# A change to a kernel

A Trainium2 kernel in raw Bass. Each change is traced through the code before it is run; then its result is given, and at the end why.

## The inputs

From the reference program:

~~~python
kernel_name = 'mk_prb_d2_jaxref_r8_09b2d6'
~~~

The reference program's inputs, by name, type and shape:

~~~text
L0_attn_x: float32 [8, 512, 128]
L0_attn_norm_w: float32 [128]
L0_attn_Wq: float32 [128, 128]
L0_attn_Wk: float32 [128, 128]
L0_attn_Wv: float32 [128, 128]
L0_attn_Wqf: float32 [8, 16]
L0_attn_Wkf: float32 [8, 16]
L0_attn_Wout: float32 [256, 128]
L0_ffn_w1_w: float32 [512, 128]
L0_ffn_w1_s: float32 [512]
L0_ffn_w2_w: float32 [512, 128]
L0_ffn_w2_s: float32 [512]
L0_ffn_h1_w: float32 [512, 512]
L0_ffn_h1_s: float32 [512]
L0_ffn_h2_w: float32 [512, 512]
L0_ffn_h2_s: float32 [512]
L0_ffn_w3_w: float32 [128, 512]
L0_ffn_w3_s: float32 [128]
L1_attn_Wq: float32 [128, 128]
L1_attn_bq: float32 [128]
L1_attn_Wk: float32 [128, 128]
L1_attn_bk: float32 [128]
L1_attn_Wv: float32 [128, 128]
L1_attn_bv: float32 [128]
L1_attn_Wo: float32 [128, 128]
L1_attn_bo: float32 [128]
L1_attn_ln_gamma: float32 [128]
L1_attn_ln_beta: float32 [128]
L1_ffn_Wg: float32 [8, 128]
L1_ffn_W1: float32 [8, 128, 512]
L1_ffn_b1: float32 [8, 512]
L1_ffn_W2: float32 [8, 512, 128]
L1_ffn_b2: float32 [8, 128]
~~~

## The kernel

This version passes the check below. Parts that the changes do not touch are left out, as marked.

~~~python
from contextlib import ExitStack
import math
import concourse.bass as bass
from concourse import mybir
F32 = mybir.dt.float32
F32R = mybir.dt.float32r
BF16 = mybir.dt.bfloat16
I32 = mybir.dt.int32
U32 = mybir.dt.uint32
ALU = mybir.AluOpType
ACT = mybir.ActivationFunctionType
AX_X = mybir.AxisListType.X
P = 128
NB, T = 8, 512
FIRST, LAST = 0, NB - 1
NT = T // P
H, D = 16, 8
G, HG = 4, 4
ROWS = 32
FC = 4
E = 8
WIN = 64
WQ = P + WIN
LIN, CAUSAL, SLIDE = range(3)
# ... lines 25 to 27 left out
SCALE = float(D) ** -0.5
TRI_AT = {0: 0, 1: 512, 3: 896, 2: 1024}
TRI_N = {j: T - P * j for j in range(NT)}
PROBS = 1280
SLIDE_AT = {j: WQ * j for j in range(NT)}
# ... lines 33 to 40 stand in the diff
STRIDE = NB * T + P
TILES = NB * T // P + E - 1
AFTER = E * STRIDE
REGION = AFTER + P * E
NOWHERE = 1 << 16
XB, OB, WB = 8, 4, 4
def tri_units(tag):
    return [f"{tag}{u}" for p in range(H // 2) for u in (f"{2 * p}a", f"{2 * p}b", f"{2 * p + 1}a", f"{2 * p + 1}b", f"_{p}")]
def slide_units(tag):
    return [f"{tag}{h}{u}" for h in range(H) for u in "ab"]
GROUP = 10
# ... lines 52 to 58 stand in the diff
    return BEHIND + min(len(SMAX_UNITS) - BEHIND, 5 * (n + 1) // 6)
LIN_WEIGH, LIN_TURN = {16: 0, 26: 1, 36: 2}, {23: 0, 33: 1}
CAUSAL_WEIGH, CAUSAL_TURN = {16: 0, 26: 1, 36: 2}, {23: 0, 33: 1}
SLIDE_WEIGH, SLIDE_TURN = {12: 0, 20: 1, 30: 2}, {17: 0, 25: 1}
def linear_order(before):
    def linear(m):
# ... lines 65 to 74 stand in the diff
            m += 1
    for n in range(BEHIND):
        units += [SMAX_UNITS[n]] + linear(m)
# ... lines 78 to 80 left out
def causal_order(before):
    units, s = [], BEHIND
# ... lines 83 to 94 left out
    units = []
# ... lines 96 to 107 left out
def dense_order(this, after):
    units = ["h1_0"] if after else []
# ... lines 110 to 113 left out
    units += [f"cols{SLIDE}"] if this else []
    units += ["h2_0"] if after else []
    units += ["mixed_first"] if this else []
# ... lines 117 to 122 stand in the diff
    for n in range(PAIRS):
        units += [CMAX_UNITS[n]] + (["gatesT"] if n == 7 else [])
# ... lines 125 to 128 left out
PARTS = {"opening": (False, False, True), "first": (False, True, True), "steady": (True, True, True), "last": (True, True, False),
# ... lines 130 to 146 left out
SHAPES = {
# ... lines 148 to 157 left out
def build(nc, dram, out):
    with ExitStack() as ctx:
# ... lines 160 to 165 left out
        norm_w, gamma, beta, bq1, bk1 = (sb(n + "_s", [P, 1]) for n in ("norm_w", "gamma", "beta", "bq1", "bk1"))
        w1T, w2T = sb("w1T_s", [P, T]), sb("w2T_s", [P, T])
        h1T, h2T, w3T = sb("h1T_s", [P, FC, T]), sb("h2T_s", [P, FC, T]), sb("w3T_s", [P, FC, P])
        s1, s2, sh1, sh2 = (sb(n + "_s", [P, FC]) for n in ("s1", "s2", "sh1", "sh2"))
        bv1, bo1 = (sb(n + "_s", [P, P]) for n in ("bv1", "bo1"))
        wq1, wk1, wv1, wo1 = (sb(n + "_s", [P, P]) for n in ("wq1", "wk1", "wv1", "wo1"))
# ... lines 172 to 179 left out
        x_in, xa, xs, xn, hrow = (sb(n, [P, NT, P]) for n in ("x_in", "xa", "xs", "xn", "hrow"))
        xnT, hT = sb("xnT_s", [P, T]), sb("hT_s", [P, T])
        bn, mv, pw, rs = sb("bn", [P, NT, 6]), sb("mv", [P, NT, 2]), sb("pw", [P, 2, NT]), sb("rs", [P, 2, NT])
        Q2, K2b = sb("Q2", [P, G, T], F32R), sb("K2", [P, H, T], F32R)
# ... lines 184 to 205 left out
            Q1, QM, K1 = sb("Q1", [P, G, T], F32R, early), sb("QM", [P, G, T], F32R, early), sb("K1", [P, H, T], F32R, early)
        W1, W2 = sb("W1_s", [P, E, T]), sb("W2_s", [P, E, FC, P])
        w_in, w_out = sb("w_in", [P, WB, T]), sb("w_out", [P, WB, T])
        hidden_a, hidden_b = ([probs[:, n + c // 2, LOW + T * (c % 2):LOW + T * (c % 2 + 1)] for c in range(FC)] for n in (0, 2))
        hidden_c = [probs[:, 2 + c // 3, T * (c % 3):T * (c % 3 + 1)] for c in range(FC)]
        spare = sb("spare", [P, T // 2])
        masked = [x.bitcast(BF16)[:, T * n:T * (n + 1)]
# ... lines 213 to 217 left out
        tile_xT = late[:, XB * ROW + OB * P:XB * ROW + (OB + 2) * P].rearrange("p (n c) -> p n c", c=P)
        tile_b1 = late[:, XB * ROW + (OB + 2) * P:XB * ROW + (OB + 2) * P + WB * FC].rearrange("p (n c) -> p n c", c=FC)
# ... lines 220 to 230 stand in the diff
            "cleared": 0, "slots_set": 0, "keys1_cleared": 0, "keys2_cleared": 0, "setup_pe": 0, "setup_dve": 0, "setup_done": 0,
            "x_loaded": 16, "stored": 16, "xa_ready": 1, "y_init": 1,
# ... lines 233 to 244 stand in the diff
        for n in range(XB):
            counts[f"tile_loaded{n}"] = 0
# ... lines 247 to 250 left out
        S = {name: ctx.enter_context(nc.semaphore(name)) for name in counts}
        def due(name, sequence, count):
            (b, ahead), each = sequence, counts[name]
            return b * each + (ahead * each + count)
        def in_bank(run, unit):
            part, b = run
# ... lines 257 to 262 left out
        def full_sem(run, unit):
            return S[f"full{PLACE[run[0]][unit][0]}"]
        def taken_sem(run, unit):
            return S[f"taken{PLACE[run[0]][unit][0]}"]
        def full_at(run, unit):
            return in_bank(run, unit) + 1
        def taken_at(run, unit):
            return in_bank(run, unit) + 1
        def bank_of(run, unit):
            return bank[PLACE[run[0]][unit][0]]
# ... lines 273 to 281 left out
        x_v = dram["x"].rearrange("b (t p) d -> b p t d", p=P)
        out_v = out.rearrange("b (t p) d -> b p t d", p=P)
# ... lines 284 to 289 stand in the diff
            setup_loads = [(wqfT, dram["wqfT"]), (wkfT, dram["wkfT"]), (wqT, dram["wqT"]), (blocks, dram["blocks"]), (ident[:, :], dram["ident"])]
            for dst, src in setup_loads:
                sp.dma_start(dst, src).then_inc(S["setup_weights"], 16)
            first_loads = [(wq[:, :], dram["wq"]), (wk[:, :], dram["wk"]), (wv[:, :], dram["wv"]), (norm_w[:, :], dram["norm_w"]),
                           (w1T[:, :], dram["w1T"]), (w2T[:, :], dram["w2T"]), (s1[:, :], dram["s1"]), (s2[:, :], dram["s2"]),
                           (causal_f, dram["causal_neg"]), (slide_f, dram["slide_neg"])]
            for dst, src in first_loads:
# ... lines 297 to 309 stand in the diff
                for s in slots:
# ... lines 311 to 317 stand in the diff
                else:
                    sp.dma_start(to[:, :, :].bitcast(F32), scratch[name].rearrange("(g i) r t -> (i r) g t", i=HG)).then_inc(S[f"slots_{name}"], 16)
# ... lines 320 to 328 stand in the diff
            def place_max(run, unit, mrow, to, sem):
                sp.wait_ge(taken_sem(run, unit), taken_at(run, unit))
                for i in range(HG):
                    row = ROWS * i + 3 * D
                    sp.dma_start(to[row:row + 1, :, :].rearrange("p g (n t) -> p (g n) t", t=P).bitcast(F32),
                                 mrow[G * NT * i:G * NT * (i + 1), :].bitcast(F32)).then_inc(S[sem], 16)
            def store(run, result_of):
                sp.wait_ge(taken_sem(run, "mixed_causal"), taken_at(run, "mixed_causal"))
                sp.sem_inc(S["unread"], 1)
                sp.dma_start(out_v[result_of], y[:, :, :]).then_inc(S["stored"], 16)
            def load_x(after_norm_of, which):
                sp.wait_ge(S["xa_ready"], due("xa_ready", after_norm_of, 1))
                sp.sem_inc(S["unread"], 1)
                sp.wait_ge(S["xn1"], due("xn1", after_norm_of, 1))
                sp.sem_inc(S["unread"], 1)
                sp.wait_ge(S["hrow1"], due("hrow1", after_norm_of, 1))
                sp.sem_inc(S["unread"], 1)
                sp.dma_start(x_in[:, :, :], x_v[which]).then_inc(S["x_loaded"], 16)
            def body(run, before, this, after):
                part, b = run
# ... lines 349 to 352 left out
                if after:
                    for name in ("q1", "k1", "qm1"):
                        split_and_send(run, (b, 1), name)
# ... lines 356 to 359 left out
                if after:
                    if this:
                        sp.wait_ge(taken_sem(run, SLIDE_UNITS[-1]), taken_at(run, SLIDE_UNITS[-1]))
# ... lines 363 to 381 stand in the diff
                place_max(("tail", NB), "causal_max", mrow_c, Q2, "placed_c")
# ... lines 383 to 388 stand in the diff
            def load_tiles():
                sp.wait_ge(S["lists_ready"], 1)
                sp.wait_ge(S["rows_sent"], due("rows_sent", (LAST, 0), NT * K2 * 16))
                sp.wait_ge(S["pads_sent"], 16 * K2 * E)
                sp.wait_ge(S["after_sent"], 16 * K2 * E)
                for i in range(K2 * TILES):
                    if i >= XB:
                        sp.wait_ge(S[f"tile_added{(i - XB) % OB}"], 16 * ((i - XB) // OB + 1))
                    row = sp.value_load(list_r[0:1, i:i + 1], min_val=0, max_val=K2 * REGION - P)
                    sp.dma_start(tile_rows[:, i % XB, :], sorted_rows[bass.ds(row, P), :]).then_inc(S[f"tile_loaded{i % XB}"], 16)
# ... lines 399 to 414 left out
        def _(pe):
            def to_bank(run, unit):
                free = in_bank(run, unit)
                if not isinstance(free, int) or free > 0:
                    pe.wait_ge(taken_sem(run, unit), free)
                return bank_of(run, unit)
            def wait_taken(run, unit):
                pe.wait_ge(taken_sem(run, unit), taken_at(run, unit))
            def turn(run, unit, tile, rows=P):
                to = to_bank(run, unit)
                for t in range(NT):
                    mm = pe.transpose(to[0:rows, t * P:(t + 1) * P], tile(t), ident[:, :])
# ... lines 427 to 429 left out
            def project_rows(run, unit, x, w, n=P):
                to = to_bank(run, unit)
                for t in range(NT):
                    mm = pe.matmul(to[:, t * n:(t + 1) * n], x[:, t * P:(t + 1) * P], w, start=True, stop=True)
                mm.then_inc(full_sem(run, unit), 1)
            def dense(run, unit, w, src, c, parts=range(FC)):
                to = bank_of(run, unit) if parts[0] else to_bank(run, unit)
                for k in parts:
                    mm = pe.matmul(to[:, :], w[:, k, c * P:(c + 1) * P], src[k], start=(k == 0), stop=(k == FC - 1))
                if parts[-1] == FC - 1:
                    mm.then_inc(full_sem(run, unit), 1)
            def scores_into(run, unit, parts):
                to = to_bank(run, unit)
                for at, left, right in parts:
                    mm = pe.matmul(to[:, at:at + right.shape[1]], left, right, start=True, stop=True, skip_group_check=True)
# ... lines 445 to 447 left out
            def slide_max(run, n):
                h, parts = n // 2, []
                for j in (2 * (n % 2), 2 * (n % 2) + 1):
                    first = 0 if j == 0 else P * j - WIN
                    parts.append((WQ * (j % 2), q_part(Q1, h, P * j, P), K1[:, h, first:P * (j + 1)]))
                scores_into(run, SMAX_UNITS[n], parts)
            def causal_max(run, n):
                def part(h, j, at):
# ... lines 456 to 463 left out
            def tri_scores(run, units, keys, buf, n):
                def part(h, j, at):
# ... lines 466 to 478 left out
            def weigh(sequence, kind, g, other=None):
# ... lines 480 to 483 left out
                else:
                    pe.wait_ge(S[f"masked{kind}"], due(f"masked{kind}", sequence, 2 * g + 2))
                if g:
                    pe.wait_ge(S[f"heads_copied{kind}"], due(f"heads_copied{kind}", sequence, g))
                elif other:
                    pe.wait_ge(S[f"heads_copied{other[0]}"], due(f"heads_copied{other[0]}", other[1], G))
                starts, widths, head = (SLIDE_AT, SLIDE_N, NT * WQ) if kind == SLIDE else (TRI_AT, TRI_N, PROBS)
                for j in range(NT):
                    for i in range(HG):
                        at = head * (i % 2) + starts[j]
                        mm = pe.matmul(heads[ROWS * i:ROWS * i + D + 1, P * j:P * j + widths[j]],
                                       V[:, j, HG * g + i, :], slot_of(kind, 2 * g + i // 2)[:, at:at + widths[j]],
                                       start=(j == 0), stop=(j == NT - 1), skip_group_check=True)
                mm.then_inc(S[f"heads_out{kind}"], 1)
            def turn_heads(run, sequence, kind, g):
                pe.wait_ge(S[f"heads_copied{kind}"], due(f"heads_copied{kind}", sequence, g + 1))
                turn(run, f"rows{kind}_{g}", lambda t: ot[:, g % 2, t * P:(t + 1) * P])
            def turn_attn(run, kind):
                wait_taken(run, f"rows{kind}_{G - 1}")
                turn(run, f"cols{kind}", lambda t: attn[:, t, :])
            def turn_max(run, unit, mx, last):
                wait_taken(run, last)
                pe.transpose(to_bank(run, unit)[:, 0:P], mx[:, :], ident[:, :]).then_inc(full_sem(run, unit), 1)
            def mix_causal(run):
                wait_taken(run, f"cols{CAUSAL}")
                to = to_bank(run, "mixed_causal")
                for t in range(NT):
                    o = to[:, t * P:(t + 1) * P]
                    pe.matmul(o, gatesT[:, t * P:(t + 1) * P], b2[:, :], start=True, stop=False)
                    mm = pe.matmul(o, attnT[:, CAUSAL, t * P:(t + 1) * P], wo1[:, :], start=False, stop=True)
                mm.then_inc(full_sem(run, "mixed_causal"), 1)
            def mix_first(run):
                for kind in (LIN, SLIDE):
                    wait_taken(run, f"cols{kind}")
                to = to_bank(run, "mixed_first")
                for t in range(NT):
# ... lines 520 to 532 stand in the diff
                width = (NT + 1) * K2 * E
                pe.matmul(to[:, 0:width], before_p[:, :], picks[:, :, :].rearrange("p t n -> p (t n)"), start=True, stop=False, skip_group_check=True)
                for t in range(NT):
                    at = (t + 1) * K2 * E
                    mm = pe.matmul(to[:, at:width].rearrange("p (t n) -> p t n", n=K2 * E), ones[:, :],
                                   picks[:, t, :].unsqueeze(1).to_broadcast([P, NT - t, K2 * E]), start=False, stop=t == NT - 1, skip_group_check=True)
                mm.then_inc(full_sem(run, "prefix"), 1)
# ... lines 540 to 542 left out
            def linear_stage(run, before):
                _, b = run
                now, previous = (b, 0), (b, -1)
                def linear(m):
                    tri_scores(run, LIN_UNITS, K1, QM, m)
                    if m in LIN_WEIGH:
                        weigh(now, LIN, LIN_WEIGH[m], (SLIDE, previous) if before else None)
                    if m in LIN_TURN:
                        turn_heads(run, now, LIN, LIN_TURN[m])
                pe.wait_ge(S["slots_k1"], due("slots_k1", now, PLACED))
                pe.wait_ge(S["slots_qm1"], due("slots_qm1", now, 16))
                for m in range(LEAD):
# ... lines 555 to 573 stand in the diff
                        linear(m)
                        m += 1
                pe.wait_ge(S["slots_q1"], due("slots_q1", now, 16))
                for n in range(BEHIND):
                    slide_max(run, n)
                    linear(m)
# ... lines 580 to 582 left out
            def causal_stage(run, before):
                _, b = run
                now, previous = (b, 0), (b, -1)
                if before:
                    pe.wait_ge(S["placed_c"], due("placed_c", previous, PLACED))
# ... lines 588 to 646 left out
            def dense_stage(run, this, after):
# ... lines 648 to 680 left out
                if this:
# ... lines 682 to 686 left out
                    project(run, "k2", wk1[:, :], hT[:, :])
                    project(run, "q2", wq1[:, :], hT[:, :])
                    if after:
                        dense(run, "h2_2", h2T, hidden_b, 2, range(3, FC))
                    pe.wait_ge(S["xn2"], due("xn2", now, 1))
                    turn(run, "xnT2", lambda t: xn[:, t, :])
# ... lines 693 to 703 stand in the diff
                        turn_gates(run, previous)
                turn_max(run, "causal_max", mx_c, CMAX_UNITS[-1])
                pe.wait_ge(S["placed_c"], due("placed_c", previous, PLACED))
                for n in range(PAIRS):
                    tri_scores(run, CAUSAL_UNITS, K2b, Q2, n)
# ... lines 709 to 720 left out
            def tile_in(i):
# ... lines 722 to 725 left out
                for c in range(FC):
                    mm = pe.matmul(tile_hidden_bank(i)[:, c * P:(c + 1) * P], w_in[:, i % WB, c * P:(c + 1) * P], tile_xT[:, i % 2, :], start=True, stop=True)
                mm.then_inc(S["tile_hidden_full"], 1)
            def tile_back(i):
# ... lines 730 to 732 left out
                for c in range(FC):
                    mm = pe.matmul(tile_out_bank(i), tile_hidden[i % 2][:, c * P:(c + 1) * P], w_out[:, i % WB, c * P:(c + 1) * P],
                                   start=c == 0, stop=c == FC - 1)
                mm.then_inc(S["tile_out_full"], 1)
# ... lines 737 to 776 left out
        def _(act):
            def evacuate(run, unit, to, func, scale=1.0, bias=0.0):
                act.wait_ge(full_sem(run, unit), full_at(run, unit))
                return act.activation(to, bank_of(run, unit)[:, :], func, scale=scale, bias=bias)
            def split_hi(run, sequence, name, bias=0.0):
                evacuate(run, name, parts_of[name][0], ACT.Identity, bias=bias).then_inc(S[f"hi_{name}"], 1)
            def probs_from(run, unit, to, func, scale, bias, n=512):
                act.wait_ge(full_sem(run, unit), full_at(run, unit))
# ... lines 785 to 787 left out
                return act.activation(to, bank, func, scale=scale, bias=bias).then_inc(taken_sem(run, unit), 1)
            def pair_slot(sequence, kind, p, other=None):
                if p >= SLOTS:
                    act.wait_ge(S[f"heads_out{kind}"], due(f"heads_out{kind}", sequence, (p - SLOTS) // 2 + 1))
# ... lines 792 to 794 left out
            def tri_unit(run, units, slot, n, func, scale, bias):
                half, u = n % 5 // 2, n % 5
                if u == 4:
                    to = slot.rearrange("p (h n) -> p h n", h=2)[:, :, 1024:PROBS]
                else:
                    to = slot[:, PROBS * half + 512 * (u % 2):PROBS * half + 512 * (u % 2 + 1)]
# ... lines 801 to 804 left out
            def gelu(run, unit, to, scale):
                evacuate(run, unit, to, ACT.Gelu, scale=scale).then_inc(taken_sem(run, unit), 1)
            def linear_stage(run, before):
                now = (run[1], 0)
                for n in range(PAIRS):
                    p = n // 5
                    if n == 10:
# ... lines 812 to 819 stand in the diff
                        act.activation(table[:, :], half_neg[:, 0:1], ACT.Exp)
                copy_heads(now, 2)
            def causal_stage(run, before):
# ... lines 823 to 835 left out
            def slide_stage(run, before, this, after):
# ... lines 837 to 839 left out
                for n in range(len(SLIDE_UNITS)):
# ... lines 841 to 845 left out
                    if n == 4 and after:
                        evacuate(run, "hT1", hT[:, :], ACT.Identity, scale=norm_w[:, 0:1]).then_inc(taken_sem(run, "hT1"), 1)
# ... lines 848 to 852 left out
                    if n == 14 and after:
                        for c in range(FC):
                            evacuate(run, f"gate{c}", hidden_a[c], ACT.Silu, scale=s1[:, c:c + 1]).then_inc(taken_sem(run, f"gate{c}"), 1)
            def dense_stage(run, this, after):
                part, b = run
                now = (b, 0)
                if after:
                    if not this:
                        act.wait_ge(S["later_weights"], 16 * LATER_LOADS)
                    for c in range(FC):
                        gelu(run, f"h1_{c}", hidden_b[c], sh1[:, c:c + 1])
                    if this:
                        act.wait_ge(S["heads_out2"], due("heads_out2", now, G))
                    for c in range(2):
                        gelu(run, f"h2_{c}", hidden_c[c], sh2[:, c:c + 1])
                if this:
# ... lines 869 to 876 stand in the diff
                    last = act.activation(tile_hidden[i % 2][:, c * P:(c + 1) * P], tile_hidden_bank(i)[:, c * P:(c + 1) * P], ACT.Gelu,
                                          bias=tile_b1[:, i % WB, c:c + 1])
                last.then_inc(S["tile_gelu"], 1)
# ... lines 880 to 883 left out
                act.activation(tile_out[:, i % OB, :], tile_out_bank(i), ACT.Identity, scale=tile_rows[:, i % XB, P:P + 1]).then_inc(S["tile_weighed"], 1)
            later_loads = [(sh1[:, :], dram["sh1"]), (h1T[:, :, :], dram["h1T"].rearrange("(c p) n -> p c n", p=P)),
# ... lines 886 to 898 stand in the diff
            dense_stage(("opening", -1), False, True)
            linear_stage(("first", FIRST), False)
            causal_stage(("first", FIRST), False)
            slide_stage(("first", FIRST), *PARTS["first"])
            dense_stage(("first", FIRST), True, True)
            with act.Fori(1, LAST) as b:
# ... lines 905 to 919 left out
        def _(pool):
            def mask_tri(run, sequence, kind, units, p):
                pair = slot_of(kind, p).rearrange("p (h n) -> p h n", h=2)
                last_unit = units[5 * p + 4]
                pool.wait_ge(taken_sem(run, last_unit), taken_at(run, last_unit))
                pool.sem_inc(S["unread"], 1)
# ... lines 926 to 930 left out
                pool.affine_select(out=last, in_=last, compare_op=ALU.is_ge, fill=0.0, base=0,
                                   pattern=[[0, 2], [1, P]], channel_multiplier=-1).then_inc(S[f"masked{kind}"], 1)
            def mask_slide(run, p):
                last_unit = SLIDE_UNITS[4 * p + 3]
                pool.wait_ge(taken_sem(run, last_unit), taken_at(run, last_unit))
                pool.sem_inc(S["unread"], 1)
                tiles = slot_of(SLIDE, p)[:, 0:2 * NT * WQ].rearrange("p (n c) -> p n c", c=WQ)
# ... lines 938 to 948 left out
                pool.tensor_tensor(xa[:, :, :], x_in[:, :, :], xn[:, :, :], ALU.add).then_inc(S["xa_ready"], 1)
            def fill_rows(now):
                pool.wait_ge(S["xn2"], due("xn2", now, 1))
                pool.sem_inc(S["unread"], 1)
                if now[0] is not FIRST:
                    pool.wait_ge(S["rows_sent"], due("rows_sent", now, 0))
                pool.sem_inc(S["unread"], 1)
# ... lines 956 to 958 left out
                pool.sem_inc(S["unread"], 1)
                pool.tensor_scalar(token[:, :], token[:, :], float(T), None, ALU.add).then_inc(S["token_laps"], 1)
# ... lines 961 to 964 left out
                    pool.sem_inc(S["unread"], 1)
                    pool.wait_ge(S["placed"], due("placed", now, 1))
                    pool.sem_inc(S["unread"], 1)
# ... lines 968 to 1003 left out
                pool.sem_inc(S["unread"], 1)
                if before:
                    pool.wait_ge(S["stored"], due("stored", now, 0))
                pool.sem_inc(S["unread"], 1)
# ... lines 1008 to 1037 left out
            pool.memset(K1[:, H // 2:H, :].bitcast(F32), 0.0).then_inc(S["keys1_cleared"], 1)
# ... lines 1039 to 1041 left out
            pool.memset(causal_neg[:, 0:T - P], 0.0)
            pool.memset(half_neg[:, :], -0.5).then_inc(S["cleared"], 1)
            pool.wait_ge(S["setup_done"], 1)
            power((0, 0), 1)
            add_input((0, 0))
            pool.memset(K2b[:, :, :].bitcast(F32), 0.0).then_inc(S["keys2_cleared"], 1)
# ... lines 1048 to 1053 stand in the diff
                body(("steady", b), *PARTS["steady"])
            body(("last", LAST), *PARTS["last"])
            for n in range(NT * K2):
                send_row((LAST, 0), n)
            send_pads()
            for p in range(H // 2):
                mask_tri(("tail", NB), (LAST, 0), CAUSAL, CAUSAL_UNITS, p)
# ... lines 1061 to 1063 left out
        def _(dve):
# ... lines 1065 to 1067 left out
            def stats(sequence, nth, src, eps_inner):
# ... lines 1069 to 1071 left out
                dve.sem_inc(S["unread"], 1)
# ... lines 1073 to 1090 left out
            def split_lo(run, sequence, name, bias=None):
                high, low = parts_of[name]
# ... lines 1093 to 1101 left out
            def row_max(run, unit, mx, heads_and_tiles):
                dve.wait_ge(full_sem(run, unit), full_at(run, unit))
                dve.sem_inc(S["unread"], 1)
                beside = masked[PLACE[run[0]][unit][0]]
                for h, j, at, mask in heads_and_tiles:
                    n = mask.shape[1]
                    to = (h % HG) * G * NT + (h // HG) * NT + j
# ... lines 1109 to 1118 left out
            def causal_max(run, n):
                def part(h, j, at):
# ... lines 1121 to 1134 left out
            def divide_rows(run, sequence, kind, g):
# ... lines 1136 to 1143 left out
                to = attn[:, :, HG * D * g:HG * D * (g + 1)].rearrange("p t (i d) -> p t i d", d=D)
# ... lines 1145 to 1149 left out
                dve.sem_inc(S["unread"], 1)
# ... lines 1151 to 1170 left out
            def place_rows(run, now):
                wide = by_expert(place[:, :, :])
                dve.wait_ge(full_sem(run, "prefix"), full_at(run, "prefix"))
                prefix = bank_of(run, "prefix")[:, 0:(NT + 1) * K2 * E].rearrange("p (t n) -> p t n", t=NT + 1)
                lap("choice_laps", now, 6, dve.tensor_tensor(place[:, :, :], prefix[:, 0:NT, :], base[:, :].unsqueeze(1).to_broadcast([P, NT, K2 * E]), ALU.add))
                dve.tensor_tensor(base[:, :], prefix[:, NT, :], base[:, :], ALU.add).then_inc(taken_sem(run, "prefix"), 1)
                lap("choice_laps", now, 7, dve.tensor_tensor(place[:, :, :], place[:, :, :], picks[:, 0:NT, :], ALU.mult))
                dve.wait_ge(S["rows_filled"], due("rows_filled", now, 2))
                dve.sem_inc(S["unread"], 1)
# ... lines 1180 to 1185 left out
                dve.sem_inc(S["unread"], 1)
# ... lines 1187 to 1191 left out
                dve.sem_inc(S["unread"], 1)
# ... lines 1193 to 1195 left out
                dve.wait_ge(taken_sem(run, "prefix"), taken_at(run, "prefix"))
                dve.tensor_scalar(pad_i[:, :], base[:, :], lane[:, 0:1], None, ALU.add).then_inc(S["pads_counted"], 1)
            def list_tiles():
# ... lines 1199 to 1208 left out
                n_rows, steps, tile_no, more, tiles, befores, starts, ends, jumps, done, expert, row = views
# ... lines 1210 to 1234 left out
                dve.sem_inc(S["lists_ready"], 1)
            def stage_tile(i):
                if i == 0:
                    dve.wait_ge(S["expert_weights"], 16 * EXPERT_LOADS)
# ... lines 1239 to 1248 left out
            def add_mixed(run, sequence):
                dve.wait_ge(S["y_init"], due("y_init", sequence, 1))
                dve.sem_inc(S["unread"], 1)
                dve.wait_ge(full_sem(run, "mixed_causal"), full_at(run, "mixed_causal"))
                dve.tensor_tensor(y[:, :, :], bank_of(run, "mixed_causal")[:, :].rearrange("p (t n) -> p t n", n=P), y[:, :, :], ALU.add)\
                    .then_inc(taken_sem(run, "mixed_causal"), 1)
            def gate(run, c):
                dve.wait_ge(taken_sem(run, f"gate{c}"), taken_at(run, f"gate{c}"))
# ... lines 1257 to 1262 stand in the diff
                _, b = run
# ... lines 1264 to 1283 stand in the diff
                    if n == 1:
                        divide_rows(run, now, LIN, 1)
# ... lines 1286 to 1456 left out
def kernel(**inputs):
# ... lines 1458 to 1461 left out
    dram = {name: nc.dram_tensor(f"in_{name}", shape, F32, kind="ExternalInput").ap() for name, shape in SHAPES.items()}
# ... lines 1463 to 1466 left out
~~~

## The check

Each version is built for the chip and then run in the instruction-level simulator with its race detector on. The run must end, and the outputs must be finite and agree with the reference within bounds. A version can fail by a data race, a semaphore race, a deadlock, NaN or inf, wrong values, a read of memory that it has not written, or a refusal by the build. The simulator fills memory that was never written with NaN and refuses most reads of bytes that still belong to an earlier tile.

## Change 1, to the kernel above

~~~diff
--- before.py
+++ after.py
@@ -33,8 +33,8 @@
 SLIDE_N = {j: min(WQ, T - P * j) for j in range(NT)}
 SLOTS = 4
 LOW = 2 * NT * WQ
-SENT, PLACED = 3 * 16, HG * 16
-SETUP_LOADS, FIRST_LOADS, LATER_LOADS, EXPERT_LOADS = 5, 10, 21, 2
+SENT, PLACED, SET = 3 * 16, HG * 16, 3 * HG * 16
+SETUP_LOADS, FIRST_LOADS, LATER_LOADS, EXPERT_LOADS = 5, 10, 27, 2
 ROUTING = 6
 K2 = 2
 ROW = P + 2
@@ -52,7 +52,7 @@
 PAIRS = G * GROUP
 LIN_UNITS, CMAX_UNITS, CAUSAL_UNITS = tri_units("lin"), tri_units("cmax"), tri_units("causal")
 SMAX_UNITS, SLIDE_UNITS = slide_units("smax"), slide_units("slide")
-LEAD, BEHIND = 12, 8
+LEAD, BEHIND = 4, 8
 def linear_by(n):
     return LEAD + (n + 1) * (PAIRS - LEAD - BEHIND) // PAIRS
 def smax_by(n):
@@ -65,10 +65,11 @@
         return [LIN_UNITS[m]] + ([f"rows{LIN}_{LIN_TURN[m]}"] if m in LIN_TURN else [])
     units = []
     for m in range(LEAD):
-        units += linear(m) + (["prefix"] if m == 3 and before else []) + (["h2_3"] if m == 5 else []) + (["third_layer"] if m == 9 else [])
+        units += linear(m) + (["prefix"] if m == 3 and before else [])
     m = LEAD
     for n in range(PAIRS):
         units += [CMAX_UNITS[n]] if before else []
+        units += ["third_layer"] if n == 0 else []
         units += ["gatesT"] if n == 7 and before else []
         while m < linear_by(n):
             units += linear(m)
@@ -117,6 +118,7 @@
     units += ["h2_1"] if after else []
     units += ["h2_2"] if after else []
     units += ["hT2", "k2", "q2", "xnT2", "v2", "logits"] if this else []
+    units += ["h2_3"] if after else []
     return units
 def tail_order():
     units = ["prefix"]
@@ -220,11 +222,11 @@
         tile_hidden = [h2T[:, n, :] for n in range(2)]
         wqT, blocks, bdm = (probs[:, 0, P * n:P * (n + 1)] for n in range(3))
         causal_f, slide_f = x1[:, 0, :], x1[:, 1:3, :].rearrange("p a n -> p (a n)")[:, 0:WQ]
-        s3 = y[:, 0, :]
+        s3, wq1_in, wk1_in = (y[:, n, :] for n in range(3))
         wqfT, wkfT = (probs[0:16, 1, P * n:P * (n + 1)] for n in range(2))
         bank = [pb(f"bank{i}") for i in range(BANKS)]
         heads = pb("heads")
-        scratch = {n: nc.dram_tensor(f"slots_of_{n}", (H, ROWS, T), F32, kind="Internal").ap() for n in ("q1", "k1", "qm1", "q2", "k2")}
+        scratch = {n: nc.dram_tensor(f"slots_of_{n}", (H, ROWS, T), F32, kind="Internal").ap() for n in ("q1", "k1", "qm1")}
         sorted_rows = nc.dram_tensor("sorted_rows", (K2 * REGION, ROW), F32, kind="Internal").ap()
         counts = {
             "unread": 0, "setup_weights": 0, "first_weights": 0, "masks_ready": 0, "later_weights": 0, "expert_weights": 0, "w3_scaled": 0,
@@ -233,12 +235,12 @@
             "stats1": 1, "stats2": 1, "powered1": 2, "powered2": 2, "xn1": 1, "xn2": 1, "hrow1": 1, "hrow2": 1, "norm1_laps": 2, "norm2_laps": 2,
             "divided0": 2 * G, "divided1": G, "divided2": G, "choice_laps": 13,
             "hi_q1": 1, "hi_k1": 1, "hi_qm1": 1, "hi_q2": 1, "hi_k2": 1,
-            "sent_q1": SENT, "sent_k1": SENT, "sent_qm1": SENT, "sent_q2": SENT, "sent_k2": SENT,
-            "slots_q1": 16, "slots_k1": PLACED, "slots_qm1": 16, "slots_q2": 16, "slots_k2": PLACED, "placed_c": PLACED, "placed_s": PLACED,
+            "sent_q1": SENT, "sent_k1": SENT, "sent_qm1": SENT, "rows_zeroed": PLACED,
+            "slots_q1": 16, "slots_k1": PLACED, "slots_qm1": 16, "slots_q2": SET, "slots_k2": SET, "placed_c": PLACED, "placed_s": PLACED,
             "masked0": H // 2, "masked1": H // 2, "masked2": H // 2, "slide_edge": H // 2, "slide_middle": H // 2,
             "heads_out0": G, "heads_out1": G, "heads_out2": G, "heads_copied0": G, "heads_copied1": G, "heads_copied2": G,
             "x1_ready": 1, "shifted": 1, "exped": 1, "gated": 1, "picked": 1, "placed": 1, "rows_filled": 2, "gates_filled": 1,
-            "token_laps": 1, "third_added": 1, "rows_sent": NT * K2 * 16,
+            "token_laps": 1, "hidden_ready": 1, "third_added": 1, "rows_sent": NT * K2 * 16,
             "routing_set": 0, "after_sent": 0, "pads_sent": 0, "pads_counted": 0, "list_laps": 0, "lists_ready": 0,
             "tile_staged": 0, "tile_turned": 0, "tile_xT_ready": 0, "tile_hidden_full": 0, "tile_gelu": 0, "tile_out_full": 0, "tile_weighed": 0,
         }
@@ -284,6 +286,13 @@
         parts_of = {"q1": (Q2[:, 0, :], Q2[:, 1, :]), "qm1": (Q2[:, 2, :], Q2[:, 3, :]), "k1": (QM[:, 0, :], QM[:, 1, :]),
                     "q2": (Q1[:, 0, :], Q1[:, 1, :]), "k2": (Q1[:, 2, :], Q1[:, 3, :])}
         slots_to = {"q1": Q1, "qm1": QM, "k1": K1, "q2": Q2, "k2": K2b}
+        def set_slots(queue, name, part, slots):
+            to = Q2[:, :, :] if name == "q2" else K2b[:, :, :]
+            for s in slots:
+                for i in range(HG):
+                    row = ROWS * i + D * s
+                    groups = slice(0, G) if name == "q2" else slice(i, H, HG)
+                    queue.dma_start(to[row:row + D, groups, :].bitcast(F32), part[ROWS * i:ROWS * (i + 1), :].bitcast(F32)).then_inc(S[f"slots_{name}"], 16)
         @block.sync
         def _(sp):
             sp.dma_start(x_in[:, :, :], x_v[0]).then_inc(S["x_loaded"], 16)
@@ -297,13 +306,13 @@
                 sp.dma_start(dst, src).then_inc(S["first_weights"], 16)
             assert (len(setup_loads), len(first_loads)) == (SETUP_LOADS, FIRST_LOADS)
             for name in scratch:
-                sp.dma_start(scratch[name][:, 3 * D:4 * D, :], dram["slot_k" if name in ("k1", "k2") else "slot_q"]).then_inc(S["slots_set"], 16)
+                sp.dma_start(scratch[name][:, 3 * D:4 * D, :], dram["slot_k" if name == "k1" else "slot_q"]).then_inc(S["slots_set"], 16)
             sp.wait_ge(S["slots_set"], 16 * len(scratch))
             def set_keys(name, cleared, parts):
                 sp.wait_ge(S[cleared], parts)
                 for i in range(HG):
                     row = ROWS * i + 3 * D
-                    sp.dma_start(slots_to[name][row:row + D, i:H:HG, :].bitcast(F32), scratch[name].rearrange("(g i) r t -> i r g t", i=HG)[i][3 * D:4 * D])\
+                    sp.dma_start(slots_to[name][row:row + D, i:H:HG, :].bitcast(F32), scratch["k1"].rearrange("(g i) r t -> i r g t", i=HG)[i][3 * D:4 * D])\
                         .then_inc(S["slots_set"], 16)
             def send(name, part, slots):
                 view = scratch[name].rearrange("h (s d) t -> s h d t", d=D)
@@ -311,7 +320,7 @@
                     sp.dma_start(view[s], part.bitcast(F32)).then_inc(S[f"sent_{name}"], 16)
             def fetch(name):
                 to = slots_to[name]
-                if name in ("k1", "k2"):
+                if name == "k1":
                     groups = scratch[name].rearrange("(g i) r t -> i r g t", i=HG)
                     for i in range(HG):
                         sp.dma_start(to[ROWS * i:ROWS * i + 3 * D, i:H:HG, :].bitcast(F32), groups[i][0:3 * D]).then_inc(S[f"slots_{name}"], 16)
@@ -320,9 +329,9 @@
             def split_and_send(run, sequence, name):
                 halves = parts_of[name]
                 sp.wait_ge(S[f"hi_{name}"], due(f"hi_{name}", sequence, 1))
-                send(name, halves[0], (0, 2) if name in ("k1", "k2") else (0, 1))
+                send(name, halves[0], (0, 2) if name == "k1" else (0, 1))
                 sp.wait_ge(taken_sem(run, name), taken_at(run, name))
-                send(name, halves[1], (1,) if name in ("k1", "k2") else (2,))
+                send(name, halves[1], (1,) if name == "k1" else (2,))
             def fetch_sent(sequence, name):
                 sp.wait_ge(S[f"sent_{name}"], due(f"sent_{name}", sequence, SENT))
                 fetch(name)
@@ -363,19 +372,27 @@
                     fetch_sent((b, 1), "k1")
                     fetch_sent((b, 1), "qm1")
                 if this:
-                    split_and_send(run, (b, 0), "k2")
-                    split_and_send(run, (b, 0), "q2")
                     if before:
                         sp.wait_ge(S["heads_out1"], due("heads_out1", (b, -1), G))
                         sp.sem_inc(S["unread"], 1)
-                    fetch_sent((b, 0), "k2")
                     if after:
                         sp.wait_ge(S["sent_q1"], due("sent_q1", (b, 1), SENT))
                         sp.sem_inc(S["unread"], 1)
-                    fetch_sent((b, 0), "q2")
+                    for i in range(HG):
+                        row = ROWS * i + 3 * D
+                        sp.dma_start(Q2[row:row + D, :, :].bitcast(F32), scratch["q1"][0:G, 3 * D:4 * D, :].rearrange("g r t -> r g t")).then_inc(S["rows_zeroed"], 16)
+                    high, low = parts_of["k2"]
+                    sp.wait_ge(S["hi_k2"], due("hi_k2", (b, 0), 1))
+                    sp.sem_inc(S["unread"], 1)
+                    set_slots(sp, "k2", high, (0, 2))
+                    sp.wait_ge(taken_sem(run, "k2"), taken_at(run, "k2"))
+                    sp.sem_inc(S["unread"], 1)
+                    set_slots(sp, "k2", low, (1,))
                 if after:
                     if this:
-                        sp.wait_ge(S["slots_q2"], due("slots_q2", (b, 0), 16))
+                        sp.wait_ge(S["slots_k2"], due("slots_k2", (b, 0), SET))
+                        sp.sem_inc(S["unread"], 1)
+                        sp.wait_ge(S["slots_q2"], due("slots_q2", (b, 0), SET))
                         sp.sem_inc(S["unread"], 1)
                     fetch_sent((b, 1), "q1")
             def tail():
@@ -383,6 +400,8 @@
                 store(("tail", NB), LAST)
             def load_experts():
                 sp.wait_ge(S["heads_out2"], due("heads_out2", (LAST, 0), G))
+                for name in ("k2", "q2"):
+                    sp.wait_ge(S[f"slots_{name}"], due(f"slots_{name}", (LAST, 0), SET))
                 sp.dma_start(W1[:, :, :], dram["W1"].rearrange("e p n -> p e n")).then_inc(S["expert_weights"], 16)
                 sp.dma_start(W2[:, :, :, :].rearrange("p e c n -> p (e c) n"), dram["W2"].rearrange("e (c p) n -> p (e c) n", p=P))\
                     .then_inc(S["expert_weights"], 16)
@@ -520,13 +539,15 @@
                     for n, kind in enumerate((LIN, SLIDE)):
                         mm = pe.matmul(to[:, t * P:(t + 1) * P], attnT[:, kind, t * P:(t + 1) * P], wout[:, n, :], start=(n == 0), stop=(n == 1))
                 mm.then_inc(full_sem(run, "mixed_first"), 1)
-            def third_layer(run):
-                wait_taken(run, f"h2_{FC - 1}")
-                to = to_bank(run, "third_layer")
-                for t in range(NT):
+            def third_layer(run, tiles):
+                if tiles[0] == 0:
+                    pe.wait_ge(S["hidden_ready"], due("hidden_ready", (run[1], 0), 1))
+                to = bank_of(run, "third_layer") if tiles[0] else to_bank(run, "third_layer")
+                for t in tiles:
                     for k in range(FC):
                         mm = pe.matmul(to[:, t * P:(t + 1) * P], hidden_c[k][:, t * P:(t + 1) * P], w3T[:, k, :], start=(k == 0), stop=(k == FC - 1))
-                mm.then_inc(full_sem(run, "third_layer"), 1)
+                if tiles[-1] == NT - 1:
+                    mm.then_inc(full_sem(run, "third_layer"), 1)
             def prefix(run, now):
                 pe.wait_ge(S["picked"], due("picked", now, 1))
                 to = to_bank(run, "prefix")
@@ -555,19 +576,18 @@
                     linear(m)
                     if m == 3 and before:
                         prefix(run, previous)
-                    if m == 5:
-                        dense(run, "h2_3", h2T, hidden_b, 3)
-                    if m == 9:
-                        if not before:
-                            pe.wait_ge(S["w3_scaled"], 1)
-                        third_layer(run)
                 if before:
-                    pe.wait_ge(S["slots_k2"], due("slots_k2", previous, PLACED))
-                    pe.wait_ge(S["slots_q2"], due("slots_q2", previous, 16))
+                    pe.wait_ge(S["rows_zeroed"], due("rows_zeroed", previous, PLACED))
+                    pe.wait_ge(S["slots_k2"], due("slots_k2", previous, SET))
+                    pe.wait_ge(S["slots_q2"], due("slots_q2", previous, SET))
+                else:
+                    pe.wait_ge(S["w3_scaled"], 3)
                 m = LEAD
                 for n in range(PAIRS):
                     if before:
                         causal_max(run, n)
+                    if n in (0, 1):
+                        third_layer(run, (2 * n, 2 * n + 1))
                     if n == 7 and before:
                         turn_gates(run, previous)
                     while m < linear_by(n):
@@ -693,11 +713,14 @@
                     project_rows(run, "v2", hT, wv1[:, :])
                     wait_taken(run, "xnT2")
                     project_rows(run, "logits", xnT, wgT[:, :], E)
+                if after:
+                    dense(run, "h2_3", h2T, hidden_b, 3)
             def tail_stage(run):
                 previous = (LAST, 0)
                 prefix(run, previous)
-                pe.wait_ge(S["slots_k2"], due("slots_k2", previous, PLACED))
-                pe.wait_ge(S["slots_q2"], due("slots_q2", previous, 16))
+                pe.wait_ge(S["rows_zeroed"], due("rows_zeroed", previous, PLACED))
+                pe.wait_ge(S["slots_k2"], due("slots_k2", previous, SET))
+                pe.wait_ge(S["slots_q2"], due("slots_q2", previous, SET))
                 for n in range(PAIRS):
                     causal_max(run, n)
                     if n == 7:
@@ -812,8 +835,6 @@
                         act.wait_ge(S["third_added"], due("third_added", now, 1))
                     slot = pair_slot(now, LIN, p) if n % 5 == 0 else slot_of(LIN, p)
                     tri_unit(run, LIN_UNITS, slot, n, ACT.Square, 0.5, 1.0)
-                    if n == 5:
-                        gelu(run, "h2_3", hidden_c[3], sh2[:, 3:4])
                     if n in (18, 28):
                         copy_heads(now, n // 10 - 1)
                     if n == 32:
@@ -869,8 +890,25 @@
                     evacuate(run, "hT2", hT[:, :], ACT.Identity, scale=gamma[:, 0:1], bias=beta[:, 0:1]).then_inc(taken_sem(run, "hT2"), 1)
                     split_hi(run, now, "k2", bk1[:, 0:1])
                     split_hi(run, now, "q2", bq1[:, 0:1])
+                    if part != "first":
+                        act.wait_ge(S["heads_out1"], due("heads_out1", (b, -1), G))
+                        act.sem_inc(S["unread"], 1)
+                    if after:
+                        act.wait_ge(S["sent_q1"], due("sent_q1", (b, 1), SENT))
+                        act.sem_inc(S["unread"], 1)
+                        act.wait_ge(S["sent_qm1"], due("sent_qm1", (b, 1), SENT))
+                        act.sem_inc(S["unread"], 1)
+                    act.wait_ge(S["hi_q2"], due("hi_q2", now, 1))
+                    act.sem_inc(S["unread"], 1)
+                    set_slots(act, "q2", parts_of["q2"][0], (0, 1))
+                    act.wait_ge(taken_sem(run, "q2"), taken_at(run, "q2"))
+                    act.sem_inc(S["unread"], 1)
+                    set_slots(act, "q2", parts_of["q2"][1], (2,))
                 if after:
                     gelu(run, "h2_2", hidden_c[2], sh2[:, 2:3])
+                    gelu(run, "h2_3", hidden_c[3], sh2[:, 3:4])
+                    act.wait_ge(taken_sem(run, "h2_3"), taken_at(run, "h2_3"))
+                    act.sem_inc(S["hidden_ready"], 1)
             def tile_gelu(i):
                 act.wait_ge(S["tile_hidden_full"], i + 1)
                 for c in range(FC):
@@ -886,13 +924,17 @@
                            (sh2[:, :], dram["sh2"]), (h2T[:, :, :], dram["h2T"].rearrange("(c p) n -> p c n", p=P)),
                            (s3, dram["s3"].partition_broadcast(P)), (w3T[:, :, :], dram["w3T"].rearrange("(c p) n -> p c n", p=P)),
                            (wout[:, :, :], dram["wout"].rearrange("a p n -> p a n")), (gamma[:, :], dram["gamma"]), (beta[:, :], dram["beta"]),
-                           (wq1[:, :], dram["wq1"]), (wk1[:, :], dram["wk1"]), (wv1[:, :], dram["wv1"]), (bq1[:, :], dram["bq1"]), (bk1[:, :], dram["bk1"]),
+                           (wq1_in, dram["wq1"]), (wk1_in, dram["wk1"]), (wv1[:, :], dram["wv1"]),
                            (bv1[:, :], dram["bv1"].partition_broadcast(P)), (wgT[:, :], dram["wgT"]), (b1[:, :], dram["b1"]),
                            (bo1[:, :], dram["bo1"].partition_broadcast(P)), (earlier[:, :], dram["earlier"]), (b2[:, :], dram["b2"]),
                            (wo1[:, :], dram["wo1"])]
             for dst, src in later_loads:
                 act.dma_start(dst, src).then_inc(S["later_weights"], 16)
-            assert len(later_loads) == LATER_LOADS
+            for to, name in ((bq1, "bq1"), (bk1, "bk1")):
+                for i in range(HG):
+                    act.dma_start(to[ROWS * i:ROWS * (i + 1), :], dram[name].rearrange("(g i r) o -> i r g o", i=HG, r=D)[i], allow_slow_non_contiguous=True)\
+                        .then_inc(S["later_weights"], 16)
+            assert len(later_loads) + 2 * HG == LATER_LOADS
             act.wait_ge(S["setup_done"], 1)
             act.wait_ge(S["first_weights"], 16 * FIRST_LOADS)
             slide_stage(("opening", -1), False, False, True)
@@ -1048,6 +1090,9 @@
             set_routing()
             pool.wait_ge(S["later_weights"], 16 * LATER_LOADS)
             pool.tensor_tensor(w3T[:, :, :], w3T[:, :, :], s3.unsqueeze(1).to_broadcast([P, FC, P]), ALU.mult).then_inc(S["w3_scaled"], 1)
+            for to, given in ((wq1, wq1_in), (wk1, wk1_in)):
+                pool.tensor_copy(to[:, :].rearrange("p (i r g) -> p i r g", r=D, g=G), given.rearrange("p (g i r) -> p i r g", i=HG, r=D))\
+                    .then_inc(S["w3_scaled"], 1)
             pool.wait_ge(S["masks_ready"], 1)
             body(("first", FIRST), *PARTS["first"])
             with pool.Fori(1, LAST) as b:
@@ -1257,6 +1302,13 @@
                 dve.wait_ge(full_sem(run, f"up{c}"), full_at(run, f"up{c}"))
                 dve.scalar_tensor_tensor(out=hidden_a[c], in0=bank_of(run, f"up{c}")[:, :], scalar=s2[:, c:c + 1],
                                          in1=hidden_a[c], op0=ALU.mult, op1=ALU.mult).then_inc(taken_sem(run, f"up{c}"), 1)
+            def add_third(run, now):
+                dve.wait_ge(S["xa_ready"], due("xa_ready", now, 1))
+                dve.sem_inc(S["unread"], 1)
+                dve.wait_ge(full_sem(run, "third_layer"), full_at(run, "third_layer"))
+                dve.sem_inc(S["third_added"], 1)
+                dve.tensor_tensor(xs[:, :, :], bank_of(run, "third_layer")[:, :].rearrange("p (t n) -> p t n", n=P), xa[:, :, :], ALU.add)\
+                    .then_inc(taken_sem(run, "third_layer"), 1)
             def take_gates(run):
                 take(run, "gatesT", gatesT[:, :], lambda x: x[0:E, :])
             def linear_stage(run, before):
@@ -1264,20 +1316,16 @@
                 now, previous = (b, 0), (b, -1)
                 if before:
                     place_rows(run, previous)
-                dve.wait_ge(S["xa_ready"], due("xa_ready", now, 1))
-                dve.sem_inc(S["unread"], 1)
-                dve.wait_ge(full_sem(run, "third_layer"), full_at(run, "third_layer"))
-                dve.sem_inc(S["third_added"], 1)
-                dve.tensor_tensor(xs[:, :, :], bank_of(run, "third_layer")[:, :].rearrange("p (t n) -> p t n", n=P), xa[:, :, :], ALU.add)\
-                    .then_inc(taken_sem(run, "third_layer"), 1)
                 for n in range(PAIRS):
                     if before:
                         causal_max(run, n)
-                    if n == 1 and before:
+                    if n == 1:
+                        add_third(run, now)
+                    if n == 2 and before:
                         weigh_experts(previous)
                     if n == 7 and before:
                         take_gates(run)
-                    if n == 23:
+                    if n == 28:
                         divide_rows(run, now, LIN, 0)
                 for n in range(BEHIND):
                     slide_max(run, n)
~~~

### Trace

1. The diff in order.
 - Constants: `SET = 3 * HG * 16` = 192; `LATER_LOADS` 21 to 27; `LEAD` 12 to 4.
 - Unit order: `h2_3` moves to the end of `dense_order`; `third_layer` moves behind `CMAX_UNITS[0]`.
 - Buffers: `wq1_in`, `wk1_in` alias `y[:, 1]`, `y[:, 2]`; scratch loses q2 and k2.
 - Semaphores: `sent_q2`, `sent_k2` go; `rows_zeroed`, `hidden_ready` come; `slots_q2`, `slots_k2` count 192.
 - `set_slots` copies halves in `Q1` straight to `Q2` (ACT queue) or `K2b` (SP queue); SP also zeroes rows of `Q2`.
 - `load_experts` gains two waits.
 - PE: `third_layer` in two parts, `h2_3` in the dense stage, new waits.
 - ACT: `h2_3` gelu in the dense stage, q2 DMAs, bias loads in 8 pieces.
 - Pool: two permuting copies. DVE: `add_third` at n == 1, `weigh_experts` at n == 2, `divide_rows` at n == 28.

2. Do the permuted rows reach the right heads? `to "p (i r g)"`, `given "p (g i r)"`: output row 32i + 4r + g holds old row 32g + 8i + r, that is head 4g+i, element r. `set_slots` reads `part[ROWS * i:ROWS * (i + 1)]`, flat order (r, g, t), and writes `to[row:row + D, groups, :]`, order r, g, t. For i=1, s=2 the destination is partitions 48..55. For q2 the groups are 0..3; for k2 `slice(1, 16, 4)` gives heads 1, 5, 9, 13. These match. The bias goes through "(g i r) o -> i r g o" with [i], so row 32i+4r+g receives the same element. Values agree.

3. Is the DMA shape legal? Destination is [8, 4, 512], source [32, 512], equal in elements. The kernel's `send` already writes [16, 8, 512] from [128, 512], and `place_max` reads 16 SBUF partitions into one. Each SBUF side here keeps its partitions in dim 0, which the Trainium skill's DMA page requires; later dims of `Q2`/`K2b` step within a row. Acceptable on the printed evidence.

4. Counts. k2: slots (0, 2) and (1,), three times four DMAs times 16 = 192. q2: (0, 1) and (2,), the same 192. `rows_zeroed`: four DMAs, 64 = PLACED. Later loads: 21 less bq1 and bk1 is 19, plus 8 is 27. `slots_set` for scratch is 16·3 through `len(scratch)`. Any other literal waiting on `slots_set` lies in left-out lines; none printed disagrees.

5. Does a Q2 write race with the q1/qm1 halves in `Q2[:, 0..3]`? On ACT, `sent_q1` and `sent_qm1` of (b, 1) are both awaited when `after` is true, and full counts mean those sends have finished. On SP, `fetch_sent((b, 1), "qm1")` precedes, and `sent_q1` is awaited. In "last" no next halves exist. PE's previous reads of `Q2` are closed by `heads_out1` of (b, -1), awaited on ACT under `part != "first"` and on SP under `before`: the weights come after all causal scores were taken. SP and ACT write disjoint partitions: 32i+24..31 against 32i..23.

6. Does the zeroing overwrite a placed maximum? `place_max` waits for the `causal_max` unit, which PE issues after `causal_max`, and PE now waits `rows_zeroed`, `slots_k2`, `slots_q2` first. Thus zeroing completes before placement; the next zeroing waits `heads_out1`. The source `scratch["q1"][0:G, 3 * D:4 * D]` is set at the beginning and sends touch only slots 0..2.

7. `K2b` in the first batch: `set_keys` waits its clear before writing on SP; with scratch k2 gone it reads `scratch["k1"]`, written from `slot_k`, the same data. The later `set_slots(sp, ...)` is behind those setup waits. The call lines themselves are left out.

8. Source lifetime in `Q1`: the high half is guarded by `hi_k2`/`hi_q2`, the low half by `taken`. `fetch_sent((b, 1), "q1")` rewrites `Q1` only after both slot semaphores reach SET. For the last batch, `load_experts` waits both before loading weights. That addition covers the early-memory reuse.

9. Semaphore crossings: could the next batch's q2 increments satisfy an old wait? They start after `heads_out1` of the preceding batch, hence after PE passed its slot waits; SP passes its own before the next sends. Each slot semaphore has one issuing queue. No crossing.

10. `h2_3`: its gelu writes `hidden_c[3]` = `probs[:, 3, 0:512]`. ACT has awaited `heads_out2` before h2_0 when `this`, so slide probabilities in slot 3 are spent. PE reads `hidden_b` after h2_0, which uses all four inputs. ACT then waits `taken` of `h2_3` and increments `hidden_ready`; from the opening, b=-1, the value is 1, and PE in "first" waits due (0, 0) = 1. A middle trip b=3 waits 4, produced in the dense stage of b=2.

11. Third layer and slots 2, 3: PE does tiles (0, 1) at n=0 and (2, 3) at n=1, in one bank; `start=True` for tile 2 clears bits only, and the earlier groups are already stopped. DVE adds after `causal_max(1)`. ACT waits `third_added` at n == 10, before p=2 uses slot 2; PE needs only units below 10 by then: `linear_by(0)` = 4, `linear_by(1)` = 5. No cycle.

12. Turns: m=23 runs when `linear_by(n)` reaches 24: 4 + 29·28//40 = 24 at n=28. DVE divides at n=28, behind `causal_max(28)`. At n=39 m reaches 32, and the BEHIND loop runs 32..39, with turn 33 at its n=1. `prefix` at m=3 is still within LEAD=4, in both order and code.

13. Could ACT's new waits deadlock? Between `h2_2` and `h2_3` stand seven units; if `h2_3` needs `h2_2`'s bank it waits for ACT's gelu, which waits q2's low half from DVE. That was projected earlier and depends on nothing after. SP's q1 sends precede too.

14. Setup: `y[:, 1:3]` is loaded by DMA and awaited via `later_weights` (432) before Pool reads it. PE's first-batch wait is `w3_scaled` ≥ 3, covering `wq1` and `wk1` before k2 and q2. The copies are SBUF to SBUF fp32 with three free dims, legal for Pool. Later writes of `y` come in `body`, after these Pool instructions; that line is left out.

15. Weighing: no fault was found. The riskiest new access is ACT's q2 DMAs into `Q2` over live halves, closed by `act.wait_ge(S["sent_qm1"], ...)` with its `sent_q1` and `heads_out1` neighbours. Left-out `y` and setup lines leave some doubt. The forecast is a pass.

Verdict before the run: it passes the check (chance of passing: 77 in 100).

### Result

The version passed the check. It also gave the right result on a Trainium2 chip.

## Why change 1 passed

A near version failed with a data race:

~~~text
RaceCondition: Single-core race (core 0)
WRITE(W1_s) without proper synchronization with prior op READ(Q1) which is DVE instruction #2874, but this WRITE is only synchronized with DVE instructions through #2873. The current op is SDMA packets on HWDGE queue of SP (qSPDynamicHW) engines 0,1,2,3,4,5,6,7,8,9,10,11,12,13,14,15 (#350 on engine 0).
[cut]
~~~

From that version to this one:

~~~diff
--- before.py
+++ after.py
@@ -401,4 +401,6 @@
             def load_experts():
                 sp.wait_ge(S["heads_out2"], due("heads_out2", (LAST, 0), G))
+                for name in ("k2", "q2"):
+                    sp.wait_ge(S[f"slots_{name}"], due(f"slots_{name}", (LAST, 0), SET))
                 sp.dma_start(W1[:, :, :], dram["W1"].rearrange("e p n -> p e n")).then_inc(S["expert_weights"], 16)
                 sp.dma_start(W2[:, :, :, :].rearrange("p e c n -> p (e c) n"), dram["W2"].rearrange("e (c p) n -> p (e c) n", p=P))\
~~~

The near version broke in the last batch. The q2 slot DMAs moved from SP to the ACT queue, so SP lost the wait on `taken` for q2 that `split_and_send(run, (b, 0), "q2")` gave it. In "last" `after` is false, so the body's `slots_q2` wait is skipped too. SP then reaches `load_experts`, whose write of `W1_s` the message sets against a read of `Q1`: the two share bytes.

The near version waited there only on `heads_out2`. Its run reports that write against a `Q1` read by DVE instruction #2874, ordered only through #2873. The message does not name that instruction; it is likely the q2 `split_lo`, since SP still waits `taken` for k2, and that function's body is left out.

This version waits `slots_k2` and `slots_q2` for the last batch's full count, `due(..., (LAST, 0), SET)`, which is 7 · 192 + 192 = 1536. The last q2 DMAs are issued behind `act.wait_ge(taken_sem(run, "q2"), taken_at(run, "q2"))`, so the full count implies that DVE's split is over, and that the slot DMAs have finished reading `Q1`. The Trainium skill's DMA page supplies the rule: the full increment means all the data has landed. The k2 wait covers SP's own DMAs out of `Q1`; no run shows that wait missing alone (not run).

The trace in hindsight. The forecast was right. Step 8 decided it: it held `load_experts` to both slot counts, though it did not name DVE's read of `Q1`, and step 15 ranked the `Q2` writes as riskier than the `W1` load. Step 13 is false in "Between `h2_2` and `h2_3` stand seven units": `hT2`, `k2`, `q2`, `xnT2`, `v2`, `logits` are six; its conclusion does not depend on the number. Steps 5, 7, 10, 14 and 15 rested partly on left-out lines: the causal weighing, the `set_keys` calls, the early dense units and the writes of `y`. The pass settles those doubts for the simulator, and the separate chip run gave the right result. Step 3's DMA shapes were accepted by the build.

To carry over. When a DMA group moves to another queue, list the waits that its old queue loses, and check in the last iteration, where conditional waits are skipped, whether a later write from the old queue into overlapping memory relied on one.
